# A change to a kernel

A Trainium2 kernel in raw Bass. Each change is traced through the code before it is run; then its result is given, and at the end why.

## The inputs

From the reference program:

~~~python
kernel_name = 'mk_seq_postln_d2_jaxref_r8_d93e1b'
~~~

The reference program's inputs, by name, type and shape:

~~~text
L0_attn_hidden_states: float32 [4, 256, 256]
L0_attn_Wq_a: float32 [256, 192]
L0_attn_q_norm_w: float32 [192]
L0_attn_Wq_b: float32 [192, 3072]
L0_attn_Wk_rope: float32 [256, 64]
L0_attn_Wkv_a: float32 [256, 64]
L0_attn_kv_norm_w: float32 [64]
L0_attn_Wkv_b: float32 [64, 4096]
L0_attn_Wo: float32 [2048, 256]
L0_ffn_gate_w: float32 [16, 256]
L0_ffn_gate_up_proj: float32 [16, 256, 256]
L0_ffn_down_proj: float32 [16, 128, 256]
L1_attn_Wq: float32 [256, 2048]
L1_attn_Wk: float32 [256, 512]
L1_attn_Wv: float32 [256, 512]
L1_attn_Wo: float32 [2048, 256]
L1_attn_bo: float32 [256]
L1_ffn_weight: float32 [256, 256]
L1_ffn_bias: float32 [256]
~~~

## The kernel

This version passes the check below. Parts that the changes do not touch are left out, as marked.

~~~python
from contextlib import ExitStack
import numpy as np
import concourse.bass as bass
from concourse import mybir
F32 = mybir.dt.float32
F32R = mybir.dt.float32r
BF16 = mybir.dt.bfloat16
ALU = mybir.AluOpType
ACT = mybir.ActivationFunctionType
AX_X = mybir.AxisListType.X
P = 128
B, T, D = 4, 256, 256
NT = B * T // P
KD = D // P
H = 16
PAIRS = H // 2
NOPE, ROPE, DV = 128, 64, 128
QL, KVL = 192, 64
KQ = QL // 2
DQ = 128
G = 4
E, FF = 16, 128
LN_EPS, RMS_EPS = 1e-5, 1e-6
NEG = -1e30
ROUTE_STEPS, FFN_STEPS, N_CONSTS = 21, 6, 9
HEAD = QL + 2 * KVL
PROJ = QL + KVL + ROPE
def shape_constants():
    pos = np.arange(T, dtype=np.float32)
    def angles(dim):
        inv = (np.float32(1.0) / np.float32(10000.0) ** (np.arange(0, dim, 2, dtype=np.float32) / np.float32(dim)))
        return (pos[:, None] * inv.astype(np.float32)[None, :]).astype(np.float32)
# ... lines 33 to 42 left out
    def parts(x):
        out, rest = [], x.astype(np.float32)
        for _ in range(3):
            hi = ((rest.view(np.uint32) + np.uint32(0x8000)) & np.uint32(0xFFFF0000)).view(np.float32)
            out.append(hi)
            rest = (rest - hi).astype(np.float32)
        return out
# ... lines 50 to 60 left out
def raw(ap):
    return ap.bitcast(F32)
def program(nc, a, out):
    with ExitStack() as ctx:
        build(nc, a, out, ctx)
def build(nc, a, out, ctx):
    def sb(name, shape, dt=F32, stack=ctx):
        return stack.enter_context(nc.sbuf_tensor(name, shape, dt))
    def sem(name):
        return ctx.enter_context(nc.semaphore(name))
    def sems(prefix, names):
        return dict(**{n: sem(f"{prefix}_{n}") for n in names.split()})
    x_tok = sb("x_tok", [P, NT, D])
    ident = sb("ident", [P, P])
# ... lines 75 to 102 left out
    bank = ctx.enter_context(nc.psum_tensor("bank", [P, 8, 512], F32))
# ... lines 104 to 108 left out
        ctx_hi1 = sb("ctx_hi1", [P, 12, P], F32R, outputs)
# ... lines 110 to 124 left out
        latT_hi = sb("latT_hi", [P, 2, B * T], F32R, early)
        latT_lo = sb("latT_lo", [P, 2, B * T], F32R, early)
# ... lines 127 to 140 left out
        comb_rows = sb("comb_rows", [P, 2, B * T], F32, moe)
        silu = sb("silu", [P, 2, 512], F32, moe)
        weighted = sb("weighted", [P, 2, 512], F32, moe)
        gate_raw = sb("gate_raw", [E, D], F32, moe)
        gate_hi = sb("gate_hi", [P, KD, P], F32R, moe)
        gate_lo = sb("gate_lo", [P, KD, P], F32R, moe)
        p_rows = sb("p_rows", [E, B * T], F32, moe)
# ... lines 148 to 168 left out
    def wo_raw_of(at):
        return wo_full if at["layer"] == 0 else wo1_raw
    def ctx_parts(layer, t):
        if layer == 0:
            return (ctx_hi1[:, 0:PAIRS], ctx_lo1[:, 0:PAIRS]) if t % 2 else (ctx_lo0[:, 0:PAIRS], ctx_lo0[:, PAIRS:H])
        if t % 2:
            return [x[:].rearrange("p k (h n) -> p (k h) n", n=P) for x in (latT_hi, latT_lo)]
        return ctx_hi0[:], ctx_lo0[:]
    ffn_w = probs[:].rearrange("p a h n -> p (a h n)")[:, 0:2 * D].rearrange("p (a n) -> p a n", a=2)
    ffn_bw = probsT[:].rearrange("p a h n -> p (a h n)")[:, 0:2 * D].rearrange("p (a n) -> p a n", a=2)
    comb_dram = nc.dram_tensor("comb_dram", (E, B * T), F32, kind="Internal").ap()
    x_dram = a["x"].rearrange("b (j p) d -> p (b j) d", p=P)
    out_dram = out.rearrange("b (j p) d -> p (b j) d", p=P)
    x_in = [sem(f"x_in{b}") for b in range(B)]
    expert_in = [sem("expert_in0"), sem("expert_in1")]
    comb_in = [sem("comb_in0"), sem("comb_in1")]
    ld = sems("load", "ident_in consts_in bf_in alibi_in wa_in wqb_in wkvb_in wo0_in gate_in wkv1_in wq1_in wo1_in ffn_in "
              "comb_out stored")
    su = sems("setup", "wa_hi wa_lo proj_done sq_done rms_var rms_sqrt rms_inv latents key_steps latT_done latT_hi_done "
              "latT_lo_done keysT_copied headT_done headT_copied fold_done fold_q_copied fold_o_copied rope_cols")
    ln = sems("norm", "xT_done xT_hi_done xT_lo_done y_done rows_added y_read stats var_ready moments_ready sqrt_done "
              "inv_ready x_new")
    mo = sems("moe", "gateT_done gate_zero gate_hi gate_lo logits_done sigmoid_done p_done step combT_done combT_copied "
              "zeros gu_hi gu_lo dn_hi dn_lo up_done silu_done weighted act act_hi act_lo down_done")
    kv = sems("kv1", "wk_hi wk_lo k_done cos_done swap_done sin_done k_ready wv_hi wv_lo v_done v_copied ones wq_perm")
    ff = sems("ffn", "abs_done step bwT_done bw_hi bw_lo")
    def attention(name, layer):
        names = ("w_hi_done w_lo_done q_done cos_done swap_done sin_done q_ready scores_done max_step max_ready "
                 "q_summed q_hi_done k_hi_done k_copied capped masked exp_done inv_ready probs_ready probsT_done "
                 "probsT_copied ctx_done ctx_norm ctxT_done "
                 "ctx_copied wo_hi_done wo_lo_done wo_lo_rest ctx_hi_done ctx_lo_done").split()
        return dict(layer=layer, **{n: sem(f"{name}_{n}") for n in names})
    at0, at1 = attention("a0", 0), attention("a1", 1)
    def scores_of(par):
        return bank[:, 2 * par:2 * par + 2, 0:3 * P]
    probsT_bank = bank[:, 4:6, 0:3 * P]
    CTX, QRY = 6, 7
    def pair_view(ap):
        return ap.rearrange("p (h t) -> p h t", h=2)
    def all_of(x, par):
        return x[:, 2 * par:2 * par + 2, :].rearrange("p a n -> p (a n)")[:, 0:6 * P]
    def keys_first(par):
        return probs[:, par, :, :].rearrange("p h n -> p (h n)")
    ctx_banks = bank[:, 4:6, 0:2 * (DV + 1)].rearrange("p h (t n) -> p h t n", t=2)
    def query_bank(p, b):
        return 4 + b if isinstance(p, int) and p == 0 and b < 2 else QRY
    def lat_bank(b):
        return (2 * b + 4) % NT
    def xT_bank(turn, b):
        return b if turn == 0 else 4 + b
    def perm_in(x, k, heads):
        return x[:, k, :].rearrange("p (h j e) -> p h e j", h=heads, e=2)
    def perm_out(x, k):
        return x[:, k, :].rearrange("p (h e j) -> p h e j", e=2, j=DQ // 2)
    def steps(eng, body):
        def pair(p, first, more):
            for b in range(B):
                body(p, b, 4 * p + b, (lambda k, b=b: not first or b >= k), True, more)
        pair(0, True, True)
        with eng.Fori(1, PAIRS - 1) as p:
            pair(p, False, True)
        pair(PAIRS - 1, False, False)
        for b in range(3):
            body(PAIRS, b, 4 * PAIRS + b, (lambda k, b=b: k > b), False, False)
    def ahead(p, b, more):
        if b == 0:
            return p, B - 1
        return (p + 1, b - 1) if more else None
    def forward(p, b, k):
        return (p, b + k) if b + k < B else (p + 1, b + k - B)
    def back(p, b, k):
        return (p, b - k) if b >= k else (p - 1, b - k + B)
    def three_pass(eng, dst, s_hi, s_lo, m_hi, m_lo, start, stop):
        eng.matmul(dst, s_hi, m_hi, start=start, stop=False, skip_group_check=True)
        eng.matmul(dst, s_hi, m_lo, start=False, stop=False, skip_group_check=True)
        return eng.matmul(dst, s_lo, m_hi, start=False, stop=stop, skip_group_check=True)
    def pe_transpose_x(eng, turn, b):
        if turn == 0:
            eng.wait_ge(x_in[b], 16)
            if b == 0:
                eng.wait_ge(ld["ident_in"], 16)
        else:
            eng.wait_ge(ln["x_new"], NT * (turn - 1) + 2 * b + 2)
        for k in range(KD):
            for j in range(2):
                mm = eng.transpose(bank[:, xT_bank(turn, b), k * T + j * P:k * T + j * P + P],
                                   x_tok[:, 2 * b + j, k * P:k * P + P], ident[:])
        mm.then_inc(ln["xT_done"], 1)
# ... lines 257 to 395 left out
    def pe_first_queries(eng, at):
        for b in range(B - 1):
            pe_queries(eng, at, 0, b)
    block = ctx.enter_context(nc.Block())
    @block.tensor
    def _(pe):
# ... lines 402 to 463 left out
        for k in range(KD):
            mm = pe.transpose(bank[:, 4, k * E:k * E + E], gate_raw[:, k * P:k * P + P], ident[0:E, 0:E])
        mm.then_inc(mo["gateT_done"], 1)
        pe_project_out(pe, at0)
        for j in range(2):
# ... lines 469 to 472 left out
            for k in range(KD):
                mm = three_pass(pe, bank[:, j, :], gate_hi[:, k, :], gate_lo[:, k, :],
                                xT_hi[:, k, 512 * j:512 * j + 512], xT_lo[:, k, 512 * j:512 * j + 512],
                                k == 0, k == KD - 1)
            mm.then_inc(mo["logits_done"], 1)
        def up(e, par, first, j, between=None):
            if j == 0:
                pe.wait_ge(mo["gu_hi"], e + 1)
                pe.wait_ge(mo["gu_lo"], e + 1)
            if not first:
                pe.wait_ge(mo["silu_done"], 2 * e + j - 1)
                pe.wait_ge(mo["weighted"], 2 * e + j - 1)
            for half in range(2):
                if half and between:
                    between()
                for k in range(KD):
                    c = k * 2 * FF + half * FF
                    mm = three_pass(pe, bank[:, 4 + 2 * j + half, :],
                                    w_hi[:, par, c:c + FF], w_lo[:, par, c:c + FF],
                                    xT_hi[:, k, 512 * j:512 * j + 512], xT_lo[:, k, 512 * j:512 * j + 512],
                                    k == 0, k == KD - 1)
            mm.then_inc(mo["up_done"], 1)
        def down(e, par, last=False):
            pe.wait_ge(mo["dn_hi"], e + 1)
            pe.wait_ge(mo["dn_lo"], e + 1)
            for j in range(2):
                pe.wait_ge(mo["act_hi"], 2 * e + j + 1)
                pe.wait_ge(mo["act_lo"], 2 * e + j + 1)
                for t in range(4 * j, 4 * j + 4):
                    mm = three_pass(pe, bank[:, t // 2, (t % 2) * D:(t % 2) * D + D],
                                    latT_hi[:, par, t * P:t * P + P], latT_lo[:, par, t * P:t * P + P],
                                    wdn_hi[:, par, :], wdn_lo[:, par, :], False, False)
                    if last and t % 2:
                        mm.then_inc(ln["y_done"], 2)
            if not last:
                mm.then_inc(mo["down_done"], 1)
        def p_transposed():
            pe.wait_ge(mo["sigmoid_done"], 2)
            for t in range(NT):
                mm = pe.transpose(bank[:, 2, t * E:t * E + E], p_rows[:, t * P:t * P + P], ident[0:E, 0:E])
            mm.then_inc(mo["p_done"], 1)
        up(0, 0, True, 0, p_transposed)
        up(0, 0, True, 1)
        up(1, 1, False, 0)
        pe.wait_ge(mo["step"], ROUTE_STEPS)
        for t in range(NT):
            mm = pe.transpose(bank[0:E, t // 4, (t % 4) * P:(t % 4) * P + P], chosen[:, 0, t, :], ident[:])
        mm.then_inc(mo["combT_done"], 1)
        up(1, 1, False, 1)
        pe.wait_ge(mo["zeros"], 1)
        pe.wait_ge(mo["combT_copied"], 1)
        for i in range(4):
            pe.matmul(bank[:, i, :], zeros_bf[:, 0:P], zeros_bf[:], start=True, stop=False, skip_group_check=True)
        down(0, 0)
        with pe.Fori(1, E // 2) as i:
            for par in range(2):
                for j in range(2):
                    up(2 * i + par, par, False, j)
                down(2 * i + par - 1, 1 - par)
        down(E - 1, 1, True)
# ... lines 533 to 592 left out
    def act_split_x(act, turn, b):
        act.wait_ge(ln["xT_done"], B * turn + b + 1)
        act.activation(xT_hi[:, :, T * b:T * b + T],
                       bank[:, xT_bank(turn, b), :].rearrange("p (k t) -> p k t", k=KD),
                       ACT.Copy).then_inc(ln["xT_hi_done"], 1)
    def tiles_before(b):
        return ((0, 1, 2, 3), (4, 5), (6, 7), ())[b]
    def act_split_ctx(act, at, tiles):
        turn = 2 * at["layer"]
        ctxT = ctxT0 if at["layer"] == 0 else ctxT1
        for t in tiles:
            act.wait_ge(at["ctx_copied"], 4 * (PAIRS - 1) + t // 2 + 1)
            if t == 0 and at["layer"] == 1:
                act.wait_ge(at["k_copied"], 4 * PAIRS)
            if t == 1:
                act.wait_ge(at["ctx_done"], 4 * PAIRS)
            if t >= 2:
                act.wait_ge(ln["y_done"], NT * turn + t - 1)
            act.activation(ctx_parts(at["layer"], t)[0], ctxT[:, :, t * P:t * P + P],
                           ACT.Copy).then_inc(at["ctx_hi_done"], 1)
    def act_split_wo(act, at, b):
        n = (PAIRS if at["layer"] == 0 else H) // 4
        if b == 0:
            act.wait_ge(at["w_lo_done"], PAIRS)
            if at["layer"] == 1:
                act.wait_ge(ld["wo1_in"], 16)
        act.activation(wo_hi[:, n * b:n * b + n, :], wo_raw_of(at)[:, n * b:n * b + n, :],
                       ACT.Copy).then_inc(at["wo_hi_done"], 1)
# ... lines 621 to 640 left out
    def act_split_w(act, at, p):
        rows = KQ if at["layer"] == 0 else P
        if not (isinstance(p, int) and p == 0):
            act.wait_ge(at["q_done"], 4 * p)
        act.activation(w_hi[0:rows, :, 0:2 * P], wq_full[0:rows, :, bass.ds(2 * P * p, 2 * P)],
                       ACT.Copy).then_inc(at["w_hi_done"], 1)
    def act_swap(act, at, p, b):
        m = 4 * p + b
        if at["layer"] == 0:
            act.wait_ge(at["cos_done"], m + 1)
        else:
            act.wait_ge(at["q_done"], m + 1)
        if not (isinstance(p, int) and m < 2):
            act.wait_ge(at["q_ready"] if at["layer"] == 0 else at["q_summed"], m - 1)
        r0, rn = (64, 32) if at["layer"] == 0 else (0, 64)
        act.activation(swapped[r0:r0 + rn, b % 2, :], bank[r0 + rn:r0 + 2 * rn, query_bank(p, b), :], ACT.Copy)
        act.activation(swapped[r0 + rn:r0 + 2 * rn, b % 2, :], bank[r0:r0 + rn, query_bank(p, b), :],
                       ACT.Copy).then_inc(at["swap_done"], 1)
# ... lines 659 to 688 left out
    def act_query_hi(act, at, p, b):
        m = 4 * p + b
        act.wait_ge(at["q_summed"], m + 1)
        if not (isinstance(p, int) and p == 0):
            act.wait_ge(at["scores_done"], m - 3)
        act.activation(q_hi[:, :, T * b:T * b + T], pair_view(q_sum[:, b % 2, :]), ACT.Copy).then_inc(at["q_hi_done"], 1)
    def act_attention1(act, at):
        def body(p, b, n, lag, own, more):
# ... lines 697 to 713 left out
            if lag(2):
                p2, b2 = back(p, b, 2)
                act.wait_ge(at["ctxT_done"], n - 1)
                act.activation(ctxT1[:, bass.ds(2 * p2, 2), T * b2:T * b2 + T], pair_view(bank[:, CTX, :]),
                               ACT.Copy).then_inc(at["ctx_copied"], 1)
            if own and not more and b == 3:
                for quarter in (1, 2, 3):
# ... lines 721 to 724 left out
    def act_first_queries(act, at):
        for b in range(B - 1):
            act_swap(act, at, 0, b)
            if at["layer"] == 1 and b >= 1:
                act_query_hi(act, at, 0, b - 1)
    @block.scalar
    def _(act):
        act.wait_ge(ld["wa_in"], 48)
        act.activation(w_hi[:, :, 0:PROJ], wa_raw[:], ACT.Copy).then_inc(su["wa_hi"], 1)
        for b in range(B):
            act_split_x(act, 0, b)
# ... lines 736 to 744 left out
        for b in range(B):
            act.wait_ge(su["latT_done"], b + 1)
            act.activation(latT_hi[0:KQ, :, T * b:T * b + T], bank[0:KQ, lat_bank(b), :].rearrange("p (k t) -> p k t", k=2),
                           ACT.Copy).then_inc(su["latT_hi_done"], 1)
            act.activation(keysT[:, 0, T * b:T * b + T], bank[:, lat_bank(b) + 1, 0:T],
                           ACT.Copy).then_inc(su["keysT_copied"], 1)
        for h in range(H):
            if h == 8:
# ... lines 753 to 758 left out
            act.activation(headT[:, h % 4, :], bank[:, 4 + h % 4, 0:QL + 2 * KVL],
                           ACT.Copy).then_inc(su["headT_copied"], 1)
        act.wait_ge(su["fold_q_copied"], H)
        act_first_queries(act, at0)
        act_attention0(act, at0)
        act.wait_ge(mo["gateT_done"], 1)
        act.wait_ge(mo["gate_zero"], 2)
        act.activation(gate_hi[:, :, 0:E], bank[:, 4, 0:KD * E].rearrange("p (k e) -> p k e", k=KD),
                       ACT.Copy).then_inc(mo["gate_hi"], 1)
        def gate_up_hi(e, par, i, first):
            act.wait_ge(expert_in[par], 32 * (i + 1))
            if not first:
                act.wait_ge(mo["up_done"], 2 * e - 2)
            act.activation(w_hi[:, par, :], wgu_raw[:, par, :], ACT.Copy).then_inc(mo["gu_hi"], 1)
        def down_hi(e, par, first):
            if not first:
                act.wait_ge(mo["down_done"], e - 1)
            act.activation(wdn_hi[:, par, :], wdn_raw[:, par, :], ACT.Copy).then_inc(mo["dn_hi"], 1)
        def activations(e, par, first):
            for j in range(2):
                act.wait_ge(mo["up_done"], 2 * e + j + 1)
                if not first:
                    act.wait_ge(mo["act_lo"], 2 * e + j - 1)
                act.activation(silu[:, j, :], bank[:, 4 + 2 * j, :], ACT.Silu).then_inc(mo["silu_done"], 1)
            if first:
                act.wait_ge(mo["combT_done"], 1)
                act.activation(p_rows[:].rearrange("e (a n) -> e a n", a=2), bank[0:E, 0:2, :],
                               ACT.Copy).then_inc(mo["combT_copied"], 1)
            for j in range(2):
                act.wait_ge(mo["act"], 2 * e + j + 1)
                if j == 0 and not first:
                    act.wait_ge(mo["down_done"], e - 1)
                act.activation(latT_hi[:, par, 512 * j:512 * j + 512], silu[:, j, :],
                               ACT.Copy).then_inc(mo["act_hi"], 1)
        act_split_ctx(act, at0, (1,))
        act.wait_ge(at0["q_done"], 4 * PAIRS)
        gate_up_hi(0, 0, 0, True)
        down_hi(0, 0, True)
        gate_up_hi(1, 1, 0, True)
        down_hi(1, 1, True)
        act_layer_norm(act, 0, at0)
        for j in range(2):
            act.wait_ge(mo["logits_done"], j + 1)
            act.activation(p_rows[:, 512 * j:512 * j + 512], bank[0:E, j, :],
                           ACT.Sigmoid).then_inc(mo["sigmoid_done"], 1)
        activations(0, 0, True)
        with act.Fori(1, E // 2) as i:
            gate_up_hi(2 * i, 0, i, False)
            activations(2 * i - 1, 1, False)
            down_hi(2 * i, 0, False)
            gate_up_hi(2 * i + 1, 1, i, False)
            activations(2 * i, 0, False)
            down_hi(2 * i + 1, 1, False)
        activations(E - 1, 1, False)
        act.wait_ge(ld["wkv1_in"], 32)
        act.wait_ge(mo["up_done"], 2 * E)
        for k in range(KD):
            act.activation(perm_out(w_hi, k), perm_in(wk_raw, k, G), ACT.Copy).then_inc(kv["wk_hi"], 1)
        act.wait_ge(mo["act"], 2 * E)
        act.activation(wv_hi, wv_raw[:], ACT.Copy).then_inc(kv["wv_hi"], 1)
        act_layer_norm(act, 1)
        for i in range(2 * G):
            act.wait_ge(kv["k_done"], i + 1)
            if i >= 2:
                act.wait_ge(kv["k_ready"], i - 1)
            act.activation(swapped[0:64, i % 2, :], bank[64:P, i % 4, :], ACT.Copy)
            act.activation(swapped[64:P, i % 2, :], bank[0:64, i % 4, :], ACT.Copy).then_inc(kv["swap_done"], 1)
        act.wait_ge(kv["wq_perm"], H)
        act_split_w(act, at1, 0)
        for t in range(NT):
# ... lines 829 to 832 left out
            act.activation(v_tok[:, t, :, 0:DV], bank[:, t % 4, :].rearrange("p (g n) -> p g n", g=G),
                           ACT.Copy).then_inc(kv["v_copied"], 1)
        act_attention1(act, at1)
        act_split_ctx(act, at1, (1,))
        act_layer_norm(act, 2, at1)
        act_layer_norm(act, 3)
    def dve_split_x(dve, turn, b):
        dve.wait_ge(ln["xT_hi_done"], B * turn + b + 1)
        sl = (slice(None), slice(None), slice(T * b, T * b + T))
        dve.tensor_tensor(xT_lo[sl], bank[:, xT_bank(turn, b), :].rearrange("p (k t) -> p k t", k=KD),
                          raw(xT_hi[sl]), ALU.subtract).then_inc(ln["xT_lo_done"], 1)
    def dve_binarise(dve):
        n_step = [0]
        def step(ins):
            n_step[0] += 1
            ins.then_inc(ff["step"], 1)
            dve.wait_ge(ff["step"], n_step[0])
        dve.wait_ge(ff["abs_done"], 2)
        step(dve.tensor_scalar(square_sum[:, 1, 0:2], square_sum[:, 0, 0:2], 1.0 / D, None, ALU.mult))
# ... lines 852 to 858 left out
    def dve_split_ctx(dve, at, tiles):
        ctxT = ctxT0 if at["layer"] == 0 else ctxT1
        for t in tiles:
            c_hi, c_lo = ctx_parts(at["layer"], t)
            dve.wait_ge(at["ctx_hi_done"], t + 1)
            dve.tensor_tensor(c_lo, ctxT[:, :, t * P:t * P + P], raw(c_hi),
                              ALU.subtract).then_inc(at["ctx_lo_done"], 1)
    def split_wo_low(eng, at, quarter):
        n = (PAIRS if at["layer"] == 0 else H) // 4
        some = slice(n * quarter, n * quarter + n)
        eng.wait_ge(at["wo_hi_done"], quarter + 1)
        if at["layer"] == 1:
            eng.wait_ge(at["scores_done"], 4 * PAIRS)
        eng.tensor_tensor(wo_lo[:, some, :], wo_raw_of(at)[:, some, :], raw(wo_hi[:, some, :]),
                          ALU.subtract).then_inc(at["wo_lo_done"] if quarter < 2 else at["wo_lo_rest"], 1)
    def dve_layer_norm(dve, turn, y_of, at=None):
        for b in range(B):
            if at:
                dve_split_ctx(dve, at, [t for t in tiles_before(b) if t > 0])
            if turn == 2 and b == 1:
                dve_binarise(dve)
            if turn == 2 and b == 3:
                dve.wait_ge(ff["bw_hi"], 1)
                dve.tensor_tensor(w_lo[:, :, 0:D], bank[:, 7, :].rearrange("p (k o) -> p k o", k=KD),
                                  raw(w_hi[:, :, 0:D]), ALU.subtract).then_inc(ff["bw_lo"], 1)
            if turn >= 2:
                dve.wait_ge(ln["rows_added"], B * (turn - 2) + b + 1)
            two, done = slice(2 * b, 2 * b + 2), NT * turn + 2 * b + 2
            dve.wait_ge(ln["y_done"], done)
            dve.tensor_tensor(x_tok[:, two, :], y_of(b), x_tok[:, two, :], ALU.add).then_inc(ln["y_read"], 2)
            dve.wait_ge(ln["y_read"], done)
            for t in (2 * b, 2 * b + 1):
                dve.bn_stats(bn_out[:, t, :], x_tok[:, t, :]).then_inc(ln["stats"], 1)
            for t in (2 * b, 2 * b + 1):
                dve.wait_ge(ln["stats"], NT * turn + t + 1)
                dve.bn_aggr(moments[:, t, :], bn_out[:, t, :]).then_inc(ln["moments_ready"], 1)
            dve.wait_ge(ln["moments_ready"], done)
            dve.tensor_scalar(var_eps[:, 0, two], moments[:, two, 1], LN_EPS, None,
                              ALU.add).then_inc(ln["var_ready"], 1)
            if turn < 3 and b >= 1:
                dve_split_x(dve, turn + 1, b - 1)
            dve.wait_ge(ln["sqrt_done"], B * turn + b + 1)
            dve.reciprocal(inv_dev[:, 0, two], deviation[:, 0, two]).then_inc(ln["inv_ready"], 1)
            dve.wait_ge(ln["inv_ready"], B * turn + b + 1)
            for t in (2 * b, 2 * b + 1):
                dve.tensor_scalar(x_tok[:, t, :], x_tok[:, t, :], moments[:, t, 0:1], inv_dev[:, 0, t:t + 1],
                                  ALU.subtract, ALU.mult).then_inc(ln["x_new"], 1)
        if turn < 3:
            dve_split_x(dve, turn + 1, B - 1)
    def y_tiles(b):
        return bank[:, 2 * (b % 2):2 * (b % 2) + 2, 0:D]
    def split_w_low(eng, at, p):
        rows = KQ if at["layer"] == 0 else P
        eng.wait_ge(at["w_hi_done"], p + 1)
        eng.tensor_tensor(w_lo[0:rows, :, 0:2 * P], wq_full[0:rows, :, bass.ds(2 * P * p, 2 * P)],
                          raw(w_hi[0:rows, :, 0:2 * P]), ALU.subtract).then_inc(at["w_lo_done"], 1)
    def cos_rows(layer):
        return rope_cos[:, layer:layer + 1, :].broadcast_to([P, 2, T])
    def sin_rows(layer, r0):
        return rope_sin[r0:P, layer:layer + 1, :].broadcast_to([P - r0, 2, T])
    def dve_cos(dve, at, p, b):
        m = 4 * p + b
        if at["layer"] == 0:
            dve.wait_ge(at["q_done"], m + 1)
        else:
            dve.wait_ge(at["swap_done"], m + 1)
            if not (isinstance(p, int) and m < 2):
                dve.wait_ge(at["q_ready"], m - 1)
        dst = qT[:, :, T * b:T * b + T] if at["layer"] == 0 else pair_view(q_sum[:, b % 2, :])
        dve.tensor_tensor(dst, pair_view(bank[:, query_bank(p, b), :]), cos_rows(at["layer"]),
                          ALU.mult).then_inc(at["cos_done"], 1)
    def dve_rope_sum(dve, at, p, b):
        m = 4 * p + b
        dve.wait_ge(at["cos_done"], m + 1)
        dve.wait_ge(at["sin_done"], m + 1)
        dve.tensor_tensor(q_sum[:, b % 2, :], q_sum[:, b % 2, :], swapped[:, b % 2, :],
                          ALU.add).then_inc(at["q_summed"], 1)
    def dve_query_lo(dve, at, p, b):
        dve.wait_ge(at["q_hi_done"], 4 * p + b + 1)
        dve.tensor_tensor(q_lo[:, :, T * b:T * b + T], pair_view(q_sum[:, b % 2, :]),
                          raw(q_hi[:, :, T * b:T * b + T]), ALU.subtract).then_inc(at["q_ready"], 1)
    def dve_keys(dve, at, p, b):
        m = 4 * p + b
        keys = keysT[:, bass.ds(p // 2, 1), T * b:T * b + T].rearrange("p g n -> p (g n)")
        if not (isinstance(p, int) and m < 2):
            dve.wait_ge(at["scores_done"], m - 1)
        dve.tensor_copy(k_hi[:, b % 2, :], keys).then_inc(at["k_hi_done"], 1)
        dve.wait_ge(at["k_hi_done"], m + 1)
        dve.tensor_tensor(k_lo[:, b % 2, :], keys, raw(k_hi[:, b % 2, :]), ALU.subtract).then_inc(at["k_copied"], 1)
    def dve_attention0(dve, at):
        scale = (NOPE + ROPE) ** -0.5
        def normalise(m, par):
            dve.wait_ge(at["exp_done"], m + 1)
            dve.reciprocal(inv_sum[:, par, :], row_sum[:, par, :]).then_inc(at["inv_ready"], 1)
            dve.wait_ge(at["inv_ready"], m + 1)
            for h in range(2):
                for tile, c0, c1 in ((0, 0, T), (1, T, T + P)):
                    i = 2 * tile + h
                    ins = dve.tensor_scalar(probs[:, par, h, c0:c1], probs[:, par, h, c0:c1],
                                            inv_sum[:, par, i:i + 1], None, ALU.mult)
            ins.then_inc(at["probs_ready"], 1)
# ... lines 960 to 1009 left out
    def dve_first_queries(dve, at):
        for b in range(B - 1):
            dve_cos(dve, at, 0, b)
            if at["layer"] == 1:
                dve_rope_sum(dve, at, 0, b)
                if b == 0:
                    dve_keys(dve, at, 0, 0)
                if b >= 1:
                    dve_query_lo(dve, at, 0, b - 1)
    @block.vector
    def _(dve):
        dve.wait_ge(su["wa_hi"], 1)
        dve.tensor_tensor(w_lo[:, :, 0:PROJ], wa_raw[:], raw(w_hi[:, :, 0:PROJ]),
                          ALU.subtract).then_inc(su["wa_lo"], 1)
        for b in range(B):
            dve_split_x(dve, 0, b)
# ... lines 1026 to 1030 left out
        def table(x, c0, c1):
            return x[:, :, c0:c1].unsqueeze(1).broadcast_to([P, B, 2, c1 - c0])
        half = ROPE // 2
        dve.tensor_tensor(kt, kr, table(key_cos, 0, ROPE), ALU.mult).then_inc(su["key_steps"], 1)
        dve.tensor_tensor(kp[:, :, :, 0:half], kr[:, :, :, half:ROPE], table(key_sin, 0, half),
                          ALU.mult).then_inc(su["key_steps"], 1)
        dve.tensor_tensor(kp[:, :, :, half:ROPE], kr[:, :, :, 0:half], table(key_sin, half, ROPE),
                          ALU.mult).then_inc(su["key_steps"], 1)
        dve.wait_ge(su["key_steps"], 3)
        dve.tensor_tensor(kt, kt, kp, ALU.add).then_inc(su["key_steps"], 1)
# ... lines 1041 to 1047 left out
        for t in range(NT):
            src = bank[:, (t + 4) % NT, :]
            dve.scalar_tensor_tensor(out=qlat_tok[:, t, :], in0=src[:, 0:QL], scalar=inv_dev[:, 0, t:t + 1],
                                     in1=qn_rows[:], op0=ALU.mult, op1=ALU.mult).then_inc(su["latents"], 1)
            dve.scalar_tensor_tensor(out=key_tok[:, (t + 4) % NT, 0:KVL], in0=src[:, QL:QL + KVL],
                                     scalar=inv_dev[:, 1, t:t + 1], in1=kvn_rows[:], op0=ALU.mult,
                                     op1=ALU.mult).then_inc(su["latents"], 1)
        for b in range(B):
            dve.wait_ge(su["latT_hi_done"], b + 1)
            sl = (slice(0, KQ), slice(None), slice(T * b, T * b + T))
            dve.tensor_tensor(latT_lo[sl], bank[0:KQ, lat_bank(b), :].rearrange("p (k t) -> p k t", k=2),
                              raw(latT_hi[sl]), ALU.subtract).then_inc(su["latT_lo_done"], 1)
        for h in range(H):
            if h == 6:
# ... lines 1062 to 1070 left out
        dve_attention0(dve, at0)
        dve.wait_ge(mo["gate_hi"], 1)
        dve.tensor_tensor(gate_lo[:, :, 0:E], bank[:, 4, 0:KD * E].rearrange("p (k e) -> p k e", k=KD),
                          raw(gate_hi[:, :, 0:E]), ALU.subtract).then_inc(mo["gate_lo"], 1)
        dve_layer_norm(dve, 0, y_tiles, at0)
        n_step = [0]
        def step(ins):
            n_step[0] += 1
            ins.then_inc(mo["step"], 1)
            dve.wait_ge(mo["step"], n_step[0])
        def wide(col):
            return best[:, col, :].unsqueeze(2).broadcast_to([P, NT, E])
        ranks = rank[:].unsqueeze(1).broadcast_to([P, NT, E])
        dve.wait_ge(ld["gate_in"], 32)
        dve.wait_ge(mo["p_done"], 1)
        p_psum = bank[:, 2, 0:NT * E].rearrange("p (t e) -> p t e", e=E)
        step(dve.tensor_reduce(best[:, 0, :], p_psum, AX_X, ALU.add))
        step(dve.reciprocal(best[:, 1, :], best[:, 0, :]))
        step(dve.tensor_tensor(p_tok[:], p_psum, wide(1), ALU.mult))
        for i in range(2):
            if i == 1:
                for j in range(2):
                    dve.wait_ge(mo["silu_done"], j + 1)
                    dve.tensor_tensor(silu[:, j, :], silu[:, j, :], bank[:, 5 + 2 * j, :],
                                      ALU.mult).then_inc(mo["weighted"], 1)
            step(dve.tensor_reduce(best[:, 2 + i, :], p_tok[:], AX_X, ALU.max))
            step(dve.tensor_tensor(scratch[:], p_tok[:], wide(2 + i), ALU.is_equal))
            step(dve.tensor_tensor(scratch[:], scratch[:], ranks, ALU.mult))
            step(dve.tensor_reduce(best[:, 4, :], scratch[:], AX_X, ALU.max))
            step(dve.tensor_tensor(chosen[:, i, :, :], scratch[:], wide(4), ALU.is_equal))
            if i == 0:
                step(dve.scalar_tensor_tensor(out=p_tok[:], in0=chosen[:, 0, :, :], scalar=-2.0, in1=p_tok[:],
                                              op0=ALU.mult, op1=ALU.add))
        step(dve.tensor_tensor(best[:, 4, :], best[:, 2, :], best[:, 3, :], ALU.add))
        step(dve.reciprocal(best[:, 5, :], best[:, 4, :]))
        for i in range(2):
            step(dve.tensor_tensor(best[:, 2 + i, :], best[:, 2 + i, :], best[:, 5, :], ALU.mult))
            step(dve.tensor_tensor(chosen[:, i, :, :], chosen[:, i, :, :], wide(2 + i), ALU.mult))
        step(dve.tensor_tensor(chosen[:, 0, :, :], chosen[:, 0, :, :], chosen[:, 1, :, :], ALU.add))
        assert n_step[0] == ROUTE_STEPS
        def expert(e, par, i, first):
            dve.wait_ge(comb_in[par], 16 * (i + 1))
            for j in range(2):
                if isinstance(e, int) and e == 0:
                    dve.wait_ge(mo["weighted"], j + 1)
                    dve.tensor_tensor(silu[:, j, :], silu[:, j, :], comb_rows[:, 0, 512 * j:512 * j + 512],
                                      ALU.mult).then_inc(mo["act"], 1)
                    continue
                dve.wait_ge(mo["up_done"], 2 * e + j + 1)
                dve.tensor_tensor(weighted[:, j, :], bank[:, 5 + 2 * j, :], comb_rows[:, par, 512 * j:512 * j + 512],
                                  ALU.mult).then_inc(mo["weighted"], 1)
                dve.wait_ge(mo["silu_done"], 2 * e + j + 1)
                dve.wait_ge(mo["weighted"], 2 * e + j + 1)
                dve.tensor_tensor(silu[:, j, :], silu[:, j, :], weighted[:, j, :], ALU.mult).then_inc(mo["act"], 1)
            for j in range(2):
                dve.wait_ge(mo["act_hi"], 2 * e + j + 1)
                if not first:
                    dve.wait_ge(mo["down_done"], e - 1)
                c = slice(512 * j, 512 * j + 512)
                dve.tensor_tensor(latT_lo[:, par, c], silu[:, j, :], raw(latT_hi[:, par, c]),
                                  ALU.subtract).then_inc(mo["act_lo"], 1)
        expert(0, 0, 0, True)
        expert(1, 1, 0, True)
        with dve.Fori(1, E // 2) as i:
            for par in range(2):
                expert(2 * i + par, par, i, False)
        dve_layer_norm(dve, 1, lambda b: bank[:, b, :].rearrange("p (t n) -> p t n", t=2))
        for i in range(2 * G):
            j, g = i // G, i % G
            dst = pair_view(keysT[:, g, 512 * j:512 * j + 512])
            dve.wait_ge(kv["swap_done"], i + 1)
            dve.tensor_tensor(dst, pair_view(bank[:, i % 4, :]), cos_rows(1), ALU.mult).then_inc(kv["cos_done"], 1)
            dve.wait_ge(kv["sin_done"], i + 1)
            dve.wait_ge(kv["cos_done"], i + 1)
            dve.tensor_tensor(dst, dst, pair_view(swapped[:, i % 2, :]), ALU.add).then_inc(kv["k_ready"], 1)
# ... lines 1146 to 1150 left out
    def pool_sin(pool, at, p, b):
        m = 4 * p + b
        r0 = 64 if at["layer"] == 0 else 0
        pool.wait_ge(at["swap_done"], m + 1)
        sw = pair_view(swapped[r0:P, b % 2, :])
        pool.tensor_tensor(sw, sw, sin_rows(at["layer"], r0), ALU.mult).then_inc(at["sin_done"], 1)
        if at["layer"] == 0:
            q = qT[r0:P, :, T * b:T * b + T]
            pool.wait_ge(at["cos_done"], m + 1)
            pool.wait_ge(at["sin_done"], m + 1)
            pool.tensor_tensor(q, q, sw, ALU.add).then_inc(at["q_ready"], 1)
# ... lines 1162 to 1182 left out
    def _(pool):
# ... lines 1184 to 1188 left out
        for k in range(2):
            src = wqb_raw[:, k, :].rearrange("p (h f) -> p h f", h=H)[:, :, NOPE:NOPE + ROPE]
            dst = wq_full[0:KQ, k, :].rearrange("p (h f) -> p h f", h=H)[:, :, KVL:P]
            pool.tensor_copy(dst, src).then_inc(su["rope_cols"], 1)
        pool.wait_ge(ld["consts_in"], 16 * N_CONSTS)
        pool.wait_ge(su["rope_cols"], 2)
        pool.wait_ge(su["fold_done"], H)
        pool.memset(raw(gate_hi[:]), 0.0).then_inc(mo["gate_zero"], 1)
        pool.memset(raw(gate_lo[:]), 0.0).then_inc(mo["gate_zero"], 1)
        pool.memset(zeros_bf[:], 0.0).then_inc(mo["zeros"], 1)
# ... lines 1199 to 1201 left out
        def low(e, par):
            pool.wait_ge(mo["gu_hi"], e + 1)
            pool.tensor_tensor(w_lo[:, par, :], wgu_raw[:, par, :], raw(w_hi[:, par, :]),
                               ALU.subtract).then_inc(mo["gu_lo"], 1)
            pool.wait_ge(mo["dn_hi"], e + 1)
            pool.tensor_tensor(wdn_lo[:, par, :], wdn_raw[:, par, :], raw(wdn_hi[:, par, :]),
                               ALU.subtract).then_inc(mo["dn_lo"], 1)
        def order_queries(h):
            src = wq1_raw[:, :, bass.ds(h * DQ, DQ)].rearrange("p k (j e) -> p k e j", e=2)
            dst = wq_full[:, :, bass.ds(h * DQ, DQ)].rearrange("p k (e j) -> p k e j", e=2)
            for k in range(KD):
                ins = pool.tensor_copy(dst[:, k], src[:, k])
            ins.then_inc(kv["wq_perm"], 1)
# ... lines 1215 to 1223 left out
        for k in range(KD):
            pool.wait_ge(kv["wk_hi"], k + 1)
            pool.tensor_tensor(perm_out(w_lo, k), perm_in(wk_raw, k, G), raw(perm_out(w_hi, k)),
                               ALU.subtract).then_inc(kv["wk_lo"], 1)
        pool.wait_ge(kv["wv_hi"], 1)
        pool.tensor_tensor(wv_lo, wv_raw[:], raw(wv_hi), ALU.subtract).then_inc(kv["wv_lo"], 1)
        pool.wait_ge(ln["y_done"], 2 * NT)
        pool.memset(v_tok[:, :, :, DV:DV + 1], 1.0).then_inc(kv["ones"], 1)
        for i in range(2 * G):
            pool.wait_ge(kv["swap_done"], i + 1)
            sw = pair_view(swapped[:, i % 2, :])
            pool.tensor_tensor(sw, sw, sin_rows(1, 0), ALU.mult).then_inc(kv["sin_done"], 1)
        pool_attention(pool, at1)
        def add_rows(turn, rows):
            for b in range(B):
                pool.wait_ge(ln["x_new"], NT * turn + 2 * b + 2)
                pool.wait_ge(ln["xT_done"], B * (turn + 1) + b + 1)
                xb = x_tok[:, 2 * b:2 * b + 2, :]
                pool.tensor_tensor(xb, xb, rows[:].unsqueeze(1).broadcast_to([P, 2, D]),
                                   ALU.add).then_inc(ln["rows_added"], 1)
# ... lines 1244 to 1247 left out
    def _(sp):
        sp.dma_start(ident[:], a["c_ident"]).then_inc(ld["ident_in"], 16)
        for b in range(B):
            sp.dma_start(x_tok[:, 2 * b:2 * b + 2, :], x_dram[:, 2 * b:2 * b + 2, :]).then_inc(x_in[b], 16)
# ... lines 1252 to 1257 left out
        for dst, name in ((qn_rows, "q_norm_w"), (kvn_rows, "kv_norm_w"), (bo_rows, "bo"), (bias_rows, "ffn_bias")):
            consts.append((dst[:], a[name].partition_broadcast(P)))
        assert len(consts) == N_CONSTS
        for dst, src in consts:
            sp.dma_start(dst, src).then_inc(ld["consts_in"], 16)
        wqb = a["Wq_b"].rearrange("(k p) n -> p k n", p=KQ)
        for k in range(2):
# ... lines 1265 to 1268 left out
        sp.wait_ge(su["rope_cols"], 2)
        sp.dma_start(gate_raw[:], a["gate_w"]).then_inc(ld["gate_in"], 16)
        sp.dma_start(rank[:], a["c_rank"]).then_inc(ld["gate_in"], 16)
        gate_up = a["gate_up"].rearrange("e (k p) f -> p e k f", p=P)
        down_w = a["down"].rearrange("e p n -> p e n")
        def load_expert(e, par):
            sp.dma_start(wgu_raw[:, par, :].rearrange("p (k f) -> p k f", k=KD),
                         gate_up[:, e, :, :]).then_inc(expert_in[par], 16)
            sp.dma_start(wdn_raw[:, par, :], down_w[:, e, :]).then_inc(expert_in[par], 16)
        def load_comb(e, par):
            sp.dma_start(comb_rows[:, par, :], comb_dram[e, :].partition_broadcast(P)).then_inc(comb_in[par], 16)
        load_expert(0, 0)
        load_expert(1, 1)
        sp.dma_start(wk_raw[:], a["Wk1"].rearrange("(k p) n -> p k n", p=P)).then_inc(ld["wkv1_in"], 16)
        sp.dma_start(wv_raw[:], a["Wv1"].rearrange("(k p) n -> p k n", p=P)).then_inc(ld["wkv1_in"], 16)
        sp.wait_ge(ln["y_done"], NT)
        sp.dma_start(wq1_raw[:], a["Wq1"].rearrange("(k p) n -> p k n", p=P)).then_inc(ld["wq1_in"], 16)
        sp.wait_ge(mo["combT_copied"], 1)
        sp.dma_start(comb_dram, p_rows[:]).then_inc(ld["comb_out"], 16)
        sp.wait_ge(ld["comb_out"], 16)
        load_comb(0, 0)
        load_comb(1, 1)
        with sp.Fori(1, E // 2) as i:
            for par in range(2):
                e = 2 * i + par
                sp.wait_ge(mo["gu_lo"], e - 1)
                sp.wait_ge(mo["dn_lo"], e - 1)
                sp.dma_start(wgu_raw[:, par, :].rearrange("p (k f) -> p k f", k=KD),
                             gate_up[:, bass.ds(e, 1), :, :].rearrange("p e k f -> p (e k) f"))\
                  .then_inc(expert_in[par], 16)
                sp.dma_start(wdn_raw[:, par, :],
                             down_w[:, bass.ds(e, 1), :].rearrange("p e n -> p (e n)")).then_inc(expert_in[par], 16)
                sp.wait_ge(mo["act"], 2 * e - 2)
                sp.dma_start(comb_rows[:, par, :],
                             comb_dram[bass.ds(e, 1), :].rearrange("e n -> (e n)").partition_broadcast(P))\
                  .then_inc(comb_in[par], 16)
        sp.wait_ge(at1["q_done"], 4 * PAIRS)
        sp.dma_start(wo1_raw[:], a["Wo1"].rearrange("(h p) n -> p h n", p=P)).then_inc(ld["wo1_in"], 16)
# ... lines 1307 to 1312 left out
_NAMES = dict(
# ... lines 1314 to 1318 left out
def kernel(**inputs):
    import concourse.bacc as bacc
    from concourse.bass_utils import run_bass_kernel_spmd
    nc = bacc.Bacc("TRN2", target_bir_lowering=False, num_devices=1)
    arrays = {f"in_{k}": np.ascontiguousarray(inputs[name]) for k, name in _NAMES.items()}
    arrays.update({f"in_{k}": v for k, v in shape_constants().items()})
    aps = {k[3:]: nc.dram_tensor(k, v.shape, mybir.dt.from_np(v.dtype), kind="ExternalInput").ap()
           for k, v in arrays.items()}
    out = nc.dram_tensor("out_0", (B, T, D), F32, kind="ExternalOutput").ap()
    program(nc, aps, out)
    return run_bass_kernel_spmd(nc, [arrays], core_ids=[0]).results[0]["out_0"]
~~~

## The check

Each version is built for the chip and then run in the instruction-level simulator with its race detector on. The run must end, and the outputs must be finite and agree with the reference within bounds. A version can fail by a data race, a semaphore race, a deadlock, NaN or inf, wrong values, a read of memory that it has not written, or a refusal by the build. The simulator fills memory that was never written with NaN and refuses most reads of bytes that still belong to an earlier tile.

## Change 1, to the kernel above

~~~diff
--- before.py
+++ after.py
@@ -188,7 +188,7 @@
               "latT_lo_done keysT_copied headT_done headT_copied fold_done fold_q_copied fold_o_copied rope_cols")
     ln = sems("norm", "xT_done xT_hi_done xT_lo_done y_done rows_added y_read stats var_ready moments_ready sqrt_done "
               "inv_ready x_new")
-    mo = sems("moe", "gateT_done gate_zero gate_hi gate_lo logits_done sigmoid_done p_done step combT_done combT_copied "
+    mo = sems("moe", "gateT_done gate_zero gate_hi gate_lo logits_done sigmoid_done p_done step combT_done combT_copied comb_ready "
               "zeros gu_hi gu_lo dn_hi dn_lo up_done silu_done weighted act act_hi act_lo down_done")
     kv = sems("kv1", "wk_hi wk_lo k_done cos_done swap_done sin_done k_ready wv_hi wv_lo v_done v_copied ones wq_perm")
     ff = sems("ffn", "abs_done step bwT_done bw_hi bw_lo")
@@ -212,6 +212,8 @@
     ctx_banks = bank[:, 4:6, 0:2 * (DV + 1)].rearrange("p h (t n) -> p h t n", t=2)
     def query_bank(p, b):
         return 4 + b if isinstance(p, int) and p == 0 and b < 2 else QRY
+    def comb_bank(e, j):
+        return 2 - 2 * e + j
     def lat_bank(b):
         return (2 * b + 4) % NT
     def xT_bank(turn, b):
@@ -511,6 +513,12 @@
             for t in range(NT):
                 mm = pe.transpose(bank[:, 2, t * E:t * E + E], p_rows[:, t * P:t * P + P], ident[0:E, 0:E])
             mm.then_inc(mo["p_done"], 1)
+        def comb_on_all(e):
+            pe.wait_ge(mo["combT_copied"], 1)
+            for j in range(2):
+                mm = pe.matmul(bank[:, comb_bank(e, j), :], ident[0:E, e:e + 1].broadcast_to([E, P]),
+                               p_rows[:, 512 * j:512 * j + 512], start=True, stop=True)
+            mm.then_inc(mo["comb_ready"], 1)
         up(0, 0, True, 0, p_transposed)
         up(0, 0, True, 1)
         up(1, 1, False, 0)
@@ -518,9 +526,10 @@
         for t in range(NT):
             mm = pe.transpose(bank[0:E, t // 4, (t % 4) * P:(t % 4) * P + P], chosen[:, 0, t, :], ident[:])
         mm.then_inc(mo["combT_done"], 1)
-        up(1, 1, False, 1)
+        up(1, 1, False, 1, lambda: comb_on_all(0))
+        comb_on_all(1)
         pe.wait_ge(mo["zeros"], 1)
-        pe.wait_ge(mo["combT_copied"], 1)
+        pe.wait_ge(mo["act"], 4)
         for i in range(4):
             pe.matmul(bank[:, i, :], zeros_bf[:, 0:P], zeros_bf[:], start=True, stop=False, skip_group_check=True)
         down(0, 0)
@@ -774,23 +783,24 @@
             if not first:
                 act.wait_ge(mo["down_done"], e - 1)
             act.activation(wdn_hi[:, par, :], wdn_raw[:, par, :], ACT.Copy).then_inc(mo["dn_hi"], 1)
-        def activations(e, par, first):
+        def silus(e, j):
+            act.wait_ge(mo["up_done"], 2 * e + j + 1)
+            dst = weighted if isinstance(e, int) and e == 1 else silu
+            if not isinstance(e, int) or e >= 2:
+                act.wait_ge(mo["act_lo"], 2 * e + j - 1)
+            act.activation(dst[:, j, :], bank[:, 4 + 2 * j, :], ACT.Silu).then_inc(mo["silu_done"], 1)
+        def high(e, par, j):
+            act.wait_ge(mo["act"], 2 * e + j + 1)
+            src = weighted if isinstance(e, int) and e == 1 else silu
+            if j == 0 and (not isinstance(e, int) or e >= 2):
+                act.wait_ge(mo["down_done"], e - 1)
+            act.activation(latT_hi[:, par, 512 * j:512 * j + 512], src[:, j, :],
+                           ACT.Copy).then_inc(mo["act_hi"], 1)
+        def activations(e, par):
             for j in range(2):
-                act.wait_ge(mo["up_done"], 2 * e + j + 1)
-                if not first:
-                    act.wait_ge(mo["act_lo"], 2 * e + j - 1)
-                act.activation(silu[:, j, :], bank[:, 4 + 2 * j, :], ACT.Silu).then_inc(mo["silu_done"], 1)
-            if first:
-                act.wait_ge(mo["combT_done"], 1)
-                act.activation(p_rows[:].rearrange("e (a n) -> e a n", a=2), bank[0:E, 0:2, :],
-                               ACT.Copy).then_inc(mo["combT_copied"], 1)
+                silus(e, j)
             for j in range(2):
-                act.wait_ge(mo["act"], 2 * e + j + 1)
-                if j == 0 and not first:
-                    act.wait_ge(mo["down_done"], e - 1)
-                act.activation(latT_hi[:, par, 512 * j:512 * j + 512], silu[:, j, :],
-                               ACT.Copy).then_inc(mo["act_hi"], 1)
-        act_split_ctx(act, at0, (1,))
+                high(e, par, j)
         act.wait_ge(at0["q_done"], 4 * PAIRS)
         gate_up_hi(0, 0, 0, True)
         down_hi(0, 0, True)
@@ -801,15 +811,29 @@
             act.wait_ge(mo["logits_done"], j + 1)
             act.activation(p_rows[:, 512 * j:512 * j + 512], bank[0:E, j, :],
                            ACT.Sigmoid).then_inc(mo["sigmoid_done"], 1)
-        activations(0, 0, True)
-        with act.Fori(1, E // 2) as i:
+        silus(0, 0)
+        silus(0, 1)
+        silus(1, 0)
+        act.wait_ge(mo["combT_done"], 1)
+        act.activation(p_rows[:].rearrange("e (a n) -> e a n", a=2), bank[0:E, 0:2, :],
+                       ACT.Copy).then_inc(mo["combT_copied"], 1)
+        silus(1, 1)
+        gate_up_hi(2, 0, 1, False)
+        for e in range(2):
+            for j in range(2):
+                high(e, e, j)
+        down_hi(2, 0, False)
+        gate_up_hi(3, 1, 1, False)
+        activations(2, 0)
+        down_hi(3, 1, False)
+        with act.Fori(2, E // 2) as i:
             gate_up_hi(2 * i, 0, i, False)
-            activations(2 * i - 1, 1, False)
+            activations(2 * i - 1, 1)
             down_hi(2 * i, 0, False)
             gate_up_hi(2 * i + 1, 1, i, False)
-            activations(2 * i, 0, False)
+            activations(2 * i, 0)
             down_hi(2 * i + 1, 1, False)
-        activations(E - 1, 1, False)
+        activations(E - 1, 1)
         act.wait_ge(ld["wkv1_in"], 32)
         act.wait_ge(mo["up_done"], 2 * E)
         for k in range(KD):
@@ -1080,6 +1104,10 @@
             dve.wait_ge(mo["step"], n_step[0])
         def wide(col):
             return best[:, col, :].unsqueeze(2).broadcast_to([P, NT, E])
+        def gated(e, j):
+            buf = (silu, weighted)[e]
+            dve.wait_ge(mo["silu_done"], 2 * e + j + 1)
+            dve.tensor_tensor(buf[:, j, :], buf[:, j, :], bank[:, 5 + 2 * j, :], ALU.mult).then_inc(mo["weighted"], 1)
         ranks = rank[:].unsqueeze(1).broadcast_to([P, NT, E])
         dve.wait_ge(ld["gate_in"], 32)
         dve.wait_ge(mo["p_done"], 1)
@@ -1089,10 +1117,7 @@
         step(dve.tensor_tensor(p_tok[:], p_psum, wide(1), ALU.mult))
         for i in range(2):
             if i == 1:
-                for j in range(2):
-                    dve.wait_ge(mo["silu_done"], j + 1)
-                    dve.tensor_tensor(silu[:, j, :], silu[:, j, :], bank[:, 5 + 2 * j, :],
-                                      ALU.mult).then_inc(mo["weighted"], 1)
+                gated(0, 0)
             step(dve.tensor_reduce(best[:, 2 + i, :], p_tok[:], AX_X, ALU.max))
             step(dve.tensor_tensor(scratch[:], p_tok[:], wide(2 + i), ALU.is_equal))
             step(dve.tensor_tensor(scratch[:], scratch[:], ranks, ALU.mult))
@@ -1108,14 +1133,9 @@
             step(dve.tensor_tensor(chosen[:, i, :, :], chosen[:, i, :, :], wide(2 + i), ALU.mult))
         step(dve.tensor_tensor(chosen[:, 0, :, :], chosen[:, 0, :, :], chosen[:, 1, :, :], ALU.add))
         assert n_step[0] == ROUTE_STEPS
-        def expert(e, par, i, first):
-            dve.wait_ge(comb_in[par], 16 * (i + 1))
+        def expert(e, par, i):
+            dve.wait_ge(comb_in[par], 16 * i)
             for j in range(2):
-                if isinstance(e, int) and e == 0:
-                    dve.wait_ge(mo["weighted"], j + 1)
-                    dve.tensor_tensor(silu[:, j, :], silu[:, j, :], comb_rows[:, 0, 512 * j:512 * j + 512],
-                                      ALU.mult).then_inc(mo["act"], 1)
-                    continue
                 dve.wait_ge(mo["up_done"], 2 * e + j + 1)
                 dve.tensor_tensor(weighted[:, j, :], bank[:, 5 + 2 * j, :], comb_rows[:, par, 512 * j:512 * j + 512],
                                   ALU.mult).then_inc(mo["weighted"], 1)
@@ -1123,17 +1143,31 @@
                 dve.wait_ge(mo["weighted"], 2 * e + j + 1)
                 dve.tensor_tensor(silu[:, j, :], silu[:, j, :], weighted[:, j, :], ALU.mult).then_inc(mo["act"], 1)
             for j in range(2):
-                dve.wait_ge(mo["act_hi"], 2 * e + j + 1)
-                if not first:
-                    dve.wait_ge(mo["down_done"], e - 1)
-                c = slice(512 * j, 512 * j + 512)
-                dve.tensor_tensor(latT_lo[:, par, c], silu[:, j, :], raw(latT_hi[:, par, c]),
-                                  ALU.subtract).then_inc(mo["act_lo"], 1)
-        expert(0, 0, 0, True)
-        expert(1, 1, 0, True)
+                low(e, par, j)
+        def low(e, par, j):
+            src = weighted if isinstance(e, int) and e == 1 else silu
+            dve.wait_ge(mo["act_hi"], 2 * e + j + 1)
+            if not isinstance(e, int):
+                dve.wait_ge(mo["down_done"], e - 1)
+            c = slice(512 * j, 512 * j + 512)
+            dve.tensor_tensor(latT_lo[:, par, c], src[:, j, :], raw(latT_hi[:, par, c]),
+                              ALU.subtract).then_inc(mo["act_lo"], 1)
+        gated(0, 1)
+        gated(1, 0)
+        gated(1, 1)
+        for e in range(2):
+            dve.wait_ge(mo["comb_ready"], e + 1)
+            for j in range(2):
+                buf = (silu, weighted)[e]
+                dve.wait_ge(mo["weighted"], 2 * e + j + 1)
+                dve.tensor_tensor(buf[:, j, :], buf[:, j, :], bank[:, comb_bank(e, j), :],
+                                  ALU.mult).then_inc(mo["act"], 1)
+        for e in range(2):
+            for j in range(2):
+                low(e, e, j)
         with dve.Fori(1, E // 2) as i:
             for par in range(2):
-                expert(2 * i + par, par, i, False)
+                expert(2 * i + par, par, i)
         dve_layer_norm(dve, 1, lambda b: bank[:, b, :].rearrange("p (t n) -> p t n", t=2))
         for i in range(2 * G):
             j, g = i // G, i % G
@@ -1275,8 +1309,6 @@
             sp.dma_start(wgu_raw[:, par, :].rearrange("p (k f) -> p k f", k=KD),
                          gate_up[:, e, :, :]).then_inc(expert_in[par], 16)
             sp.dma_start(wdn_raw[:, par, :], down_w[:, e, :]).then_inc(expert_in[par], 16)
-        def load_comb(e, par):
-            sp.dma_start(comb_rows[:, par, :], comb_dram[e, :].partition_broadcast(P)).then_inc(comb_in[par], 16)
         load_expert(0, 0)
         load_expert(1, 1)
         sp.dma_start(wk_raw[:], a["Wk1"].rearrange("(k p) n -> p k n", p=P)).then_inc(ld["wkv1_in"], 16)
@@ -1286,8 +1318,6 @@
         sp.wait_ge(mo["combT_copied"], 1)
         sp.dma_start(comb_dram, p_rows[:]).then_inc(ld["comb_out"], 16)
         sp.wait_ge(ld["comb_out"], 16)
-        load_comb(0, 0)
-        load_comb(1, 1)
         with sp.Fori(1, E // 2) as i:
             for par in range(2):
                 e = 2 * i + par
~~~

### Trace

1. Hunks in order.
- `sems("moe", ...)`: adds `comb_ready`.
- `comb_bank(e, j)`: e=0 gives banks 2, 3; e=1 gives banks 0, 1.
- PE: adds `comb_on_all`, matmuls of a broadcast `ident` column against `p_rows`, passed as `between` in `up(1, 1, False, 1)` and then called for e=1. The wait before the zero matmuls becomes `act` >= 4.
- ACT: `activations` is split into `silus` and `high`, with expert 1 using `weighted`. The line `act_split_ctx(act, at0, (1,))` stands among the deleted lines. Experts 0 to 2 are unrolled and the loop now starts at 2.
- DVE: `gated` and `low` are added, `expert` now waits for `16 * i`, and experts 0 and 1 are handled by hand.
- SP: `load_comb` and its two calls are gone.

2. `comb_on_all(e)`: is the matmul legal? The stationary operand is `ident[0:E, e:e + 1].broadcast_to([E, P])`, 16 partitions by 128 columns with step 0. The moving operand is `p_rows`, 16 by 512. Both are F32 in SBUF. The output is 512 fp32 columns, which the Trainium skill gives as exactly one PSUM bank. With e selecting one row, each output partition receives row e, the value `comb_rows` used to carry. Nothing is wrong in the shapes.

3. Banks 2 and 3 for e=0. The DVE reads `p_psum` in bank 2 during the first routing steps. PE has already passed `pe.wait_ge(mo["step"], ROUTE_STEPS)`, so those reads are complete. Bank 3 held layer-norm input of turn 0, whose tensor_tensor precedes routing on the DVE and feeds `ln["y_read"]`, on which the DVE itself waits. Both banks are free.

4. Banks 0 and 1 for e=1. They hold the transposed `chosen`; ACT copies them to `p_rows` and increments `combT_copied`. `comb_on_all` waits for that 1 before writing, and the same wait covers the read of `p_rows`. The zero matmuls then overwrite banks 0 to 3 after `act` >= 4, that is, after all four DVE multiplies that read them.

5. Is there a cycle at expert 1? PE `up(1, 1, False, 0)` waits `silu_done` >= 1 and `weighted` >= 1; the latter comes from `gated(0, 0)` inside routing. That increments `up_done` to 3, so ACT runs `silus(1, 0)`, waits `combT_done`, copies, then waits `up_done` >= 4 in `silus(1, 1)`. PE `up(1, 1, False, 1)` needs `silu_done` >= 2 and `weighted` >= 2; `gated(0, 1)` follows routing. Its middle call needs `combT_copied`, which ACT supplies before asking for `up_done` 4. No cycle here.

6. Expert counts. `act` reaches 4 after the two `comb_ready` waits. `high` for e=0, 1 waits 1 to 4; `low` waits `act_hi` 1 to 4. `gate_up_hi(2, 0, 1, False)` waits `expert_in[0]` >= 64 and `up_done` >= 2, and `down_hi(2, 0, False)` waits `down_done` >= 1, which `down(0, 0)` gives. For the loop, `comb_in[par]` >= 16 at i=1 matches SP's first in-loop load, and i=7 needs 112, the seventh load. The loop at i=2 takes expert 3 then 4; at i=7 it takes 13 then 14, followed by 15. Counts agree.

7. `weighted` as expert 1's buffer. ACT writes it, the DVE multiplies it twice, behind `silu_done` and then `weighted` counts, ACT reads it in `high`, and `low(1, 1, j)` waits `act_hi` 3 and 4 before the DVE's `expert(2)` overwrites it. `silus(2, j)` waits `act_lo` 3+j before reusing `silu`, past `low(0, ...)`. Closed.

8. The deleted `act_split_ctx(act, at0, (1,))`. Does another printed line split tile 1 of layer 0? The after version has `act_split_ctx(act, at1, (1,))` for layer 1 only. The remaining calls must be in `act_attention0` and `act_layer_norm`, which are left out. The diff does not touch them.

9. What depends on it? The call wrote `ctx_parts(0, 1)[0]`, that is `ctx_hi1[:, 0:PAIRS]`, and gave one increment of `ctx_hi_done`. The DVE's `dve_layer_norm(dve, 0, y_tiles, at0)` still splits tiles 1 to 7, each with `dve.wait_ge(at["ctx_hi_done"], t + 1)`, so tile 7 needs 8. One ACT activation per tile gives 8 in the passing version; with tile 1 removed, 7 remain. This assumes the unseen ACT code does not split tile 1 a second time; the separate explicit `(1,)` calls for each layer, with a `t == 1` wait of their own, fit one increment per tile.

10. How far does it get? Tile 2 on ACT waits `y_done` >= 1. If `pe_project_out` (left out) gives that for tile 0 alone, ACT's tile 2 raises the count to 2 and the DVE's tile-1 wait is met by the wrong tile, reading `ctx_hi1`, which tile 1 never filled. Whether those bytes were never written or hold data of an overlaid buffer is not printed; the `ctx_done` wait at t == 1 hints at an overlay. If the projection counts otherwise, ACT stalls at tile 2 and the DVE at tile 1 at once.

11. On either path the DVE cannot pass tile 7: the wait asks for 8, and `ctx_hi_done` can reach 7 at most. Then `y_done` and `x_new` do not complete for turn 0, the gate logits and routing never start, and PE, ACT and SP wait behind them.

12. Weighing. The expert rewrite holds by count and by bank. The dropped split of tile 1 leaves a wait that no increment can satisfy, expected on every schedule. A read of the unfilled `ctx_hi1` could be reported earlier, but rests on unseen allocation and projection lines. The forecast is a hang in layer 0's output projection, with an unwritten read as the second possibility.

Verdict before the run: it deadlocks (chance of passing: 4 in 100).

### Result

The version read memory that it had not written, or went out of bounds.

~~~text
RuntimeError: Attempt to read data for sbuf tensor ctx_hi1 (id: 39) accessed memory that's potentially conflicting with
  - probs (line 68, 
~~~

## Trying a fix

Steps 8 to 10 found the fault; step 10's second outcome occurred. The message, cut after `line 68`, refuses a read of `ctx_hi1` over bytes belonging to `probs`. The deleted `act_split_ctx(act, at0, (1,))` must return at its old place, with its write, waits and `ctx_hi_done` increment.

~~~diff
--- before.py
+++ after.py
@@ -802,4 +802,5 @@
             for j in range(2):
                 high(e, par, j)
+        act_split_ctx(act, at0, (1,))
         act.wait_ge(at0["q_done"], 4 * PAIRS)
         gate_up_hi(0, 0, 0, True)
~~~

With the call back, tile 1 writes `ctx_hi1` after `ctx_done` reaches 4 * PAIRS, and `ctx_hi_done` can again reach 8 with each count meaning its own tile. The line adds no new wait beyond those of the passing kernel. The remaining risk is a second fault in the expert rewrite, which has not yet run: the fp32 broadcast matmul or the reuse of `weighted`. Its counts and banks hold on recounting, so a pass is likely. Chance of passing: 90 in 100.

The patched version failed with a data race.

~~~text
RaceCondition: Single-core race (core 0)
WRITE(weighted) without proper synchronization with prior op READ(weighted) which is DVE instruction #460, but this WRITE is only synchronized with DVE instructions through #459.
Prior Instruction I-3930 : DVE TensorTensor wait:S[moe_act_hi]>=3 out=[dt.float32r@latT_lo_set+1024:[[2048, 128], [1, 512]]] in=[dt.float32@weighted_set:[[1024, 128], [1, 512]], dt.float32@latT_hi_set+1024:[[2048, 128], [1, 512]]] op=AluOpType.subtract  update:S[moe_act_lo]++1
Current Instruction I-3948 : DVE TensorTensor wait:S[moe_up_done]>=R[DVE_tmp_3945] out=[dt.float32@weighted_set:[[1024, 128], [1, 512]]] in=[dt.float32@bank_set+2560:[[4096, 128], [1, 512]], dt.float32@comb_rows_set:[[2048, 128], [1, 512]]] op=AluOpType.mult  update:S[moe_weighted]++1
  F
~~~

### A second try, on top of the first

The first fault is gone: the run is past layer 0's `ctx_hi1`, and a race that it hid now shows. The prior instruction, I-3930, is `low(1, 1, 0)`: it waits `moe_act_hi` >= 3, reads `weighted` and raises `moe_act_lo`. The current one, I-3948, is `expert(2)`'s first multiply; its printed wait is on `moe_up_done`, and it overwrites those bytes. DVE program order is not taken as completion: I-3930 is #460, while the write is ordered only through #459. Step 7 called this closed by `act_hi`, which precedes the read. Making `weighted` expert 1's buffer set it off. The DVE must wait `act_lo` >= 4 before its loop; once there covers both halves, and later experts read `silu` in `low`. The message is cut after `F`.

~~~diff
--- before.py
+++ after.py
@@ -1167,4 +1167,5 @@
             for j in range(2):
                 low(e, e, j)
+        dve.wait_ge(mo["act_lo"], 4)
         with dve.Fori(1, E // 2) as i:
             for par in range(2):
~~~

The four `low` calls before the loop raise `act_lo` to exactly 4, so the wait can be met and orders both reads of `weighted` before `expert(2)` writes it. It cannot deadlock, because those calls precede it on the DVE and need only `act_hi` 1 to 4. Later increments follow the wait. A further race in the unrolled experts could still be hidden, but the other buffer reuses recount as closed. Chance of passing: 88 in 100.

The patched version passed the check.

The run confirms that both hunks together pass the check; the patched version was not run on a chip. The patch cures both faults and keeps the change. The run does not test the new wait's size: `expert(2)`'s write to `weighted` for j = 0 needs only `act_lo` >= 3. One wait of 4 also puts the first write behind `low(1, 1, 1)`, whose bytes it does not touch.

The first try misnames the outcome: the refused read is the first outcome in step 10, and the stall at tile 1 is the second.

## Why change 1 failed

A count tells a tile only if that tile's split raises it: the deleted call kept tile 1's fill ahead of tile 2's increment on ACT. A chip would be harmed there (not run): tile 1's high part would be old `probs` bytes, and with `ctx_hi_done` one increment short, the DVE would then wait without end.

The checker's rule for the second fault is that DVE program order does not stand for completion. Before the change, expert 1's last read of `weighted` raised `act`, and the DVE's own `act_hi` waits covered that. The run shows that the check refuses the uncovered write; it does not show whether a chip would be harmed by it.

The trace in hindsight. Step 12 went wrong: it ranked the hang above a read that comes earlier, at tile 1. Step 10 left open whether tile 2 could run. Printed code points to the answer, though `pe_project_out` is left out: `act.wait_ge(ln["y_done"], NT * turn + t - 1)` is 1 for t = 2, and tile 2 reuses tile 0's `ctx_lo0`, so tile 0 should likely suffice. Overlaid or unwritten, the read falls under the result given.

Step 7's "Closed" was also unsound, as the run of the first try shows. Its `act_hi` waits order ACT's reads of `weighted`, but no wait ahead of `expert(2)`'s first write to `weighted`, for j = 0, covered the completion of the DVE's own `low(1, 1, 0)`. The `act_lo` waits in `silus(2, j)` stand on ACT, and that write does not wait for them. Step 12's "holds by count and by bank" left this SBUF buffer out.

To carry over. When a deleted line both fills a buffer and increments a counting semaphore, check whether a later tile's increment can satisfy the earlier tile's wait; the stale read then comes before any hang. When a buffer gains a new last reader, check that a wait or an explicit drain covers that read before the next write, even on the same engine.
